# Splitting the tail of the final feed-forward stage: value matmul, gating, residual and stores of the last block in three spans

A Trainium2 kernel in raw Bass, reviewed for correctness before it was run.

## The reference

~~~python
import numpy as np
import jax
import jax.numpy as jnp
def _softmax(x, axis=-1):
    return jax.nn.softmax(x, axis=axis)
def _gelu(x):
    return jax.nn.gelu(x, approximate=True)
def _silu(x):
    return jax.nn.silu(x)
def _sigmoid(x):
    return jax.nn.sigmoid(x)
def _layernorm(x, axis=-1, eps=1e-05):
    m = jnp.mean(x, axis=axis, keepdims=True)
    v = jnp.var(x, axis=axis, keepdims=True)
    return (x - m) / jnp.sqrt(v + eps)
def _scatter_add(tgt, idx, src, axis=0):
    return tgt.at[idx].add(src)
def _segment_sum(src, seg, n):
    return jax.ops.segment_sum(src, seg, n)
kernel_name = 'mk_macaron_d1_jaxref_r4_b3d023'
def setup_inputs(seed: int=0):
    np.random.seed(seed)
    _w = jnp.asarray
    def _L0_attn_setup():
        import jax, jax.numpy as jnp
        import numpy as np
        DIM = 256
        N_QUAT = DIM // 4
        LN_EPS = 1e-05
        NORM_EPS = 1e-12
        def quat_mul(q1, q2):
            r1, i1, j1, k1 = (q1[..., 0], q1[..., 1], q1[..., 2], q1[..., 3])
            r2, i2, j2, k2 = (q2[..., 0], q2[..., 1], q2[..., 2], q2[..., 3])
            r = r1 * r2 - i1 * i2 - j1 * j2 - k1 * k2
            i = r1 * i2 + i1 * r2 + j1 * k2 - k1 * j2
            j = r1 * j2 - i1 * k2 + j1 * r2 + k1 * i2
            k = r1 * k2 + i1 * j2 - j1 * i2 + k1 * r2
            return jnp.stack([r, i, j, k], axis=-1)
        def quat_conj(q):
            return q * jnp.array([1.0, -1.0, -1.0, -1.0], dtype=q.dtype)
        key = jax.random.key(seed)
        ks = jax.random.split(key, 7)
        B, L, D = (4, 1024, DIM)
        s = 1.0 / np.sqrt(D)
        return {'x': jax.random.normal(ks[0], (B, L, D), dtype=jnp.float32), 'Wk': jax.random.normal(ks[1], (D, D), dtype=jnp.float32) * s, 'bk': jnp.zeros((D,), dtype=jnp.float32), 'Wv': jax.random.normal(ks[2], (D, D), dtype=jnp.float32) * s, 'bv': jnp.zeros((D,), dtype=jnp.float32), 'ln_g': jnp.ones((D,), dtype=jnp.float32), 'ln_b': jnp.zeros((D,), dtype=jnp.float32), 'Wo': jax.random.normal(ks[3], (D, D), dtype=jnp.float32) * s, 'bo': jnp.zeros((D,), dtype=jnp.float32)}
    _L0_attn_in = _L0_attn_setup()
    def _L0_ffn_setup():
        import jax, jax.numpy as jnp
        import numpy as np
        DIM = 256
        def _reference_tuple_inner(x, W_r, W_k, W_v, mu_r, mu_k):
            B, T, C = x.shape
            x_prev = jnp.concatenate([jnp.zeros((B, 1, C), x.dtype), x[:, :-1, :]], axis=1)
            xr = mu_r * x + (1.0 - mu_r) * x_prev
            xk = mu_k * x + (1.0 - mu_k) * x_prev
            r = jax.nn.sigmoid(jnp.einsum('btc,dc->btd', xr, W_r))
            k = jnp.einsum('btc,dc->btd', xk, W_k)
            k_act = jnp.square(jax.nn.relu(k))
            out = r * jnp.einsum('btc,dc->btd', k_act, W_v)
            new_state = x[:, -1, :]
            return (out, new_state)
        key = jax.random.key(seed)
        ks = jax.random.split(key, 6)
        B, T, C = (8, 512, DIM)
        x = jax.random.normal(ks[0], (B, T, C), dtype=jnp.float32)
        s = 1.0 / np.sqrt(C)
        W_r = jax.random.uniform(ks[1], (C, C), jnp.float32, -s, s)
        W_k = jax.random.uniform(ks[2], (C, C), jnp.float32, -s, s)
        W_v = jax.random.uniform(ks[3], (C, C), jnp.float32, -s, s)
        mu_r = jax.random.uniform(ks[4], (C,), jnp.float32)
        mu_k = jax.random.uniform(ks[5], (C,), jnp.float32)
        return {'x': x, 'W_r': W_r, 'W_k': W_k, 'W_v': W_v, 'mu_r': mu_r, 'mu_k': mu_k}
    _L0_ffn_in = _L0_ffn_setup()
    _d = {'L0_attn_x': _L0_attn_in['x'], 'L0_attn_Wk': _L0_attn_in['Wk'], 'L0_attn_bk': _L0_attn_in['bk'], 'L0_attn_Wv': _L0_attn_in['Wv'], 'L0_attn_bv': _L0_attn_in['bv'], 'L0_attn_ln_g': _L0_attn_in['ln_g'], 'L0_attn_ln_b': _L0_attn_in['ln_b'], 'L0_attn_Wo': _L0_attn_in['Wo'], 'L0_attn_bo': _L0_attn_in['bo'], 'L0_ffn_W_r': _L0_ffn_in['W_r'], 'L0_ffn_W_k': _L0_ffn_in['W_k'], 'L0_ffn_W_v': _L0_ffn_in['W_v'], 'L0_ffn_mu_r': _L0_ffn_in['mu_r'], 'L0_ffn_mu_k': _L0_ffn_in['mu_k']}
    _x0 = _d['L0_attn_x']
    _d['L0_attn_x'] = jax.random.normal(jax.random.fold_in(jax.random.key(seed), 1), (2, 4096, 256), dtype=_x0.dtype)
    del _x0
    return _d
def reference(L0_attn_x, L0_attn_Wk, L0_attn_bk, L0_attn_Wv, L0_attn_bv, L0_attn_ln_g, L0_attn_ln_b, L0_attn_Wo, L0_attn_bo, L0_ffn_W_r, L0_ffn_W_k, L0_ffn_W_v, L0_ffn_mu_r, L0_ffn_mu_k):
    def _L0_attn_ref(x, Wk, bk, Wv, bv, ln_g, ln_b, Wo, bo):
        import jax, jax.numpy as jnp
        import numpy as np
        DIM = 256
        N_QUAT = DIM // 4
        LN_EPS = 1e-05
        NORM_EPS = 1e-12
        def quat_mul(q1, q2):
            r1, i1, j1, k1 = (q1[..., 0], q1[..., 1], q1[..., 2], q1[..., 3])
            r2, i2, j2, k2 = (q2[..., 0], q2[..., 1], q2[..., 2], q2[..., 3])
            r = r1 * r2 - i1 * i2 - j1 * j2 - k1 * k2
            i = r1 * i2 + i1 * r2 + j1 * k2 - k1 * j2
            j = r1 * j2 - i1 * k2 + j1 * r2 + k1 * i2
            k = r1 * k2 + i1 * j2 - j1 * i2 + k1 * r2
            return jnp.stack([r, i, j, k], axis=-1)
        def quat_conj(q):
            return q * jnp.array([1.0, -1.0, -1.0, -1.0], dtype=q.dtype)
        B, L, D = x.shape
        keys = (x @ Wk.T + bk).reshape(B, L, N_QUAT, 4)
        knorm = jnp.linalg.norm(keys, axis=-1, keepdims=True)
        keys = keys / jnp.maximum(knorm, NORM_EPS)
        values = (x @ Wv.T + bv).reshape(B, L, N_QUAT, 4)
        bound = quat_mul(values, keys)
        memory = jnp.cumsum(bound, axis=1)
        retrieved = quat_mul(memory, quat_conj(keys)).reshape(B, L, D)
        positions = jnp.arange(1, L + 1, dtype=x.dtype)
        retrieved = retrieved / jnp.sqrt(positions)[None, :, None]
        mu = jnp.mean(retrieved, axis=-1, keepdims=True)
        var = jnp.var(retrieved, axis=-1, keepdims=True)
        normed = (retrieved - mu) / jnp.sqrt(var + LN_EPS) * ln_g + ln_b
        return x + (normed @ Wo.T + bo)
    def _L0_ffn_ref(x, W_r, W_k, W_v, mu_r, mu_k):
        import jax, jax.numpy as jnp
        import numpy as np
        DIM = 256
        def _reference_tuple_inner(x, W_r, W_k, W_v, mu_r, mu_k):
            B, T, C = x.shape
            x_prev = jnp.concatenate([jnp.zeros((B, 1, C), x.dtype), x[:, :-1, :]], axis=1)
            xr = mu_r * x + (1.0 - mu_r) * x_prev
            xk = mu_k * x + (1.0 - mu_k) * x_prev
            r = jax.nn.sigmoid(jnp.einsum('btc,dc->btd', xr, W_r))
            k = jnp.einsum('btc,dc->btd', xk, W_k)
            k_act = jnp.square(jax.nn.relu(k))
            out = r * jnp.einsum('btc,dc->btd', k_act, W_v)
            new_state = x[:, -1, :]
            return (out, new_state)
        return _reference_tuple_inner(x, W_r, W_k, W_v, mu_r, mu_k)[0]
    x = L0_attn_x
    x = x + 0.5 * _L0_ffn_ref(_layernorm(x, axis=-1), L0_ffn_W_r, L0_ffn_W_k, L0_ffn_W_v, L0_ffn_mu_r, L0_ffn_mu_k)
    x = x + _L0_attn_ref(_layernorm(x, axis=-1), L0_attn_Wk, L0_attn_bk, L0_attn_Wv, L0_attn_bv, L0_attn_ln_g, L0_attn_ln_b, L0_attn_Wo, L0_attn_bo)
    x = x + 0.5 * _L0_ffn_ref(_layernorm(x, axis=-1), L0_ffn_W_r, L0_ffn_W_k, L0_ffn_W_v, L0_ffn_mu_r, L0_ffn_mu_k)
    return x
_drawn_inputs = setup_inputs
def setup_inputs(seed=0):
    import zlib
    import numpy as np
    out = dict(_drawn_inputs(seed))
    spreads = {'L0_attn_bk': (0.0, 0.1),
     'L0_attn_bv': (0.0, 0.1),
     'L0_attn_ln_g': (1.0, 0.2),
     'L0_attn_ln_b': (0.0, 0.1),
     'L0_attn_bo': (0.0, 0.1)}
    factors = {'L0_ffn_W_r': 4.445, 'L0_ffn_mu_r': 8.0}
    for name, (base, spread) in spreads.items():
        noise = np.random.default_rng([zlib.crc32(name.encode()), seed]).standard_normal(out[name].shape)
        drawn = base * np.exp(spread * noise) if base else spread * noise
        out[name] = jnp.asarray(drawn.astype(out[name].dtype))
    for name, factor in factors.items():
        out[name] = (out[name] * factor).astype(out[name].dtype)
    return out
~~~

## The kernel before

This version passed the check below.

Parts that the change does not touch are left out, as marked.

~~~python
from contextlib import ExitStack
import concourse.bass as bass
from concourse import mybir
F32 = mybir.dt.float32
F32R = mybir.dt.float32r
BF16 = mybir.dt.bfloat16
I32 = mybir.dt.int32
ALU = mybir.AluOpType
ACT = mybir.ActivationFunctionType
P = 128
LN_EPS = 1e-5
NORM_EPS = 1e-12
STAT = 6
def need(engine, semaphore, count):
    if isinstance(count, int) and count <= 0:
        return
    engine.wait_ge(semaphore, count)
def rounds(engine, n, before, peel, body, at_once):
    def has(done, left):
        return lambda b, d: b + d >= -2 * done and b + d < 2 * (left + 1)
    for done in range(before):
        body(done, has(done, peel))
    assert (n - peel - before) % at_once == 0
    if at_once == 1:
        with engine.Fori(before, n - peel) as j:
            body(j, has(before, peel))
    else:
        with engine.Fori(0, (n - peel - before) // at_once) as k:
            for i in range(at_once):
                body(k * at_once + (before + i), has(before, peel))
    for left in reversed(range(peel)):
        body(n - 1 - left, has(n, left))
BIND_PLUS, BIND_MINUS, BIND_REST = (5, 3, 12, 10), (0, 6, 9, 15), ((11, 8, 7, 4), (14, 13, 2, 1))
RET_PLUS, RET_MINUS, RET_REST = (13, 1, 14, 2), (0, 6, 9, 15), ((7, 12, 3, 8), (10, 11, 4, 5))
def picked(products, slots):
    a, b, c, d = slots
    assert a + d == b + c
    n = products.shape[-1]
    first = products[:, a, :]
    return bass.AP(tensor=first.tensor, offset=first.offset,
                   ap=[list(first.ap[0]), [(c - a) * n, 2], [(b - a) * n, 2], [1, n]])
def at(j, b, d):
    return j + (b + d) // 2, (b + d) % 2
def macaron(nc, x, w_kv, w_o, w_r, w_k, w_v, columns, out):
    B, L, D = x.shape
    FC = D // P
    NT = L // P
    Q = D // 4
    CT = 4
    CW = CT * P
    NJ = NT // CT
    NP = NT // 2
    NS = B * NJ
    MS = B * NP
    assert B == 2 and D == 2 * P and L % CW == 0
    with ExitStack() as ctx:
        def sb(name, shape, dt=F32):
            return ctx.enter_context(nc.sbuf_tensor(name, shape, dt))
        def sem(name):
            return ctx.enter_context(nc.semaphore(name))
# ... lines 61 to 109 left out
        relu_k = sb("relu_k", [P, FC, CW])
        kact = sb("kact", [P, FC, CW])
        xn_early = relu_k[:, :, :].rearrange("p f n -> p (f n)").rearrange("p (t n) -> p t n", n=D)
        gating_buffers = sb("gating_buffers", [P, 2, CT * D])
# ... lines 114 to 137 left out
        rhalf = sb("rhalf", [P, 2, 2, D])
        bound = kact[:, :, :].rearrange("p b (t n) -> p b t n", n=D)
        ret = sb("ret", [P, 2, 2, D])
        normed = sb("normed", [P, 2, D])
        normedT = sb("normedT", [P, FC, 2 * P])
        bank = [ctx.enter_context(nc.psum_tensor(f"bank{i}", [P, 2, 512], F32)) for i in range(4)]
# ... lines 144 to 146 left out
        v_flat = v_ps.rearrange("p h n -> p (h n)")
        v_tok = v_ps.rearrange("p h (t n) -> p (h t) n", n=D)
        t_bank = bank[0][:, 0, :].rearrange("p (f t) -> p f t", f=FC)
        keys = bank[0][:, 1, :].rearrange("p (t n) -> p t n", t=2)
# ... lines 151 to 153 left out
        o_bank = bank[3][:, 1, :].rearrange("p (t n) -> p t n", t=2)
        def tiles(tile, n):
            return res[:, bass.ds(tile * D, n * D)].rearrange("p (t n) -> p t n", n=D)
        def rows(dram, b, j, n):
            return dram[b, bass.ds(j * (n * P), n * P), :].rearrange("(t p) n -> p t n", p=P)
        first_in = sem("first_in")
# ... lines 160 to 179 left out
        x_in = [sem(f"x_in{b}") for b in range(2)]
        x_out = [sem(f"x_out{b}") for b in range(2)]
        FFN_SEMS = ["st_done", "stats_done", "var_done", "rstd_done", "shift_done", "xn_done", "T_done", "carry_done", "xnT_done",
                    "diff_done", "xk_done", "xkhi_done", "xklo_done", "xr_done", "xrhi_done", "xrlo_done", "k_done",
                    "relu_done", "kact_done", "r_done", "gate_done", "v_done", "gated_done", "res_done"]
        ffn_sems = [{n: sem(f"f{i}_{n}") for n in FFN_SEMS} for i in range(2)]
        MEM_SEMS = ["x_st_done", "x_mv_done", "x_moments_done", "x_var_done", "x_power_done", "x_std_done", "x_rstd_done", "x_scales_done", "x_gain_done", "st_done", "mv_done", "std_done", "rstd_done", "xn_done", "T_done", "xnT_done",
# ... lines 187 to 193 left out
        upto_done, after_done = for_tiles("upto"), for_tiles("after")
        def x_ready(engine, stage, b, j):
            if stage == 0:
                engine.wait_ge(x_in[b], 16 * (j + 1))
            else:
                engine.wait_ge(m["x_done"], 2 * CT // 2 * j + b + CT // 2 + 1)
        block = ctx.enter_context(nc.Block())
        def quarters(ap):
            return ap.rearrange("p (y x n) -> p y x n", y=2, x=2)
        def bind_half(engine, j, b, i, h):
            s = 2 * j + b
            p = bprod[:, i, :, :]
            if h == 0:
                engine.wait_ge(bprod_done[i], s + 1)
                need(engine, bound_done[i], s)
                engine.tensor_tensor(quarters(bhalf[:, i, 0, :]), picked(p, BIND_PLUS), picked(p, BIND_MINUS), ALU.subtract)
            else:
                engine.tensor_tensor(quarters(bhalf[:, i, 1, :]), picked(p, BIND_REST[0]), picked(p, BIND_REST[1]),
                                     ALU.add).then_inc(bhalf_done[i], 1)
# ... lines 213 to 217 left out
        def ret_half(engine, j, b, i, h):
            s = 2 * j + b
            p = rprod[:, i, :, :]
            if h == 0:
                engine.wait_ge(rprod_done[i], s + 1)
                need(engine, ret_done[i], s)
                engine.tensor_tensor(quarters(rhalf[:, i, 0, :]), picked(p, RET_PLUS), picked(p, RET_MINUS), ALU.subtract)
            else:
                engine.tensor_tensor(quarters(rhalf[:, i, 1, :]), picked(p, RET_REST[0]), picked(p, RET_REST[1]),
                                     ALU.add).then_inc(rhalf_done[i], 1)
# ... lines 228 to 235 left out
            ops.tensor_tensor(xk_lo[:, :, :], xk[:, :, :], xk_hi[:, :, :].bitcast(F32),
                              ALU.subtract).then_inc(e["xklo_done"], 1)
        @block.sync
        def _(sp):
            def load_x(b, j):
                sp.dma_start(tiles(b * NT + j * CT, CT), rows(x, b, j, CT)).then_inc(x_in[b], 16)
            def load_weights(i, w):
                sp.dma_start(wffn[:, i, :, :], w.rearrange("(f p) n -> p f n", p=P)).then_inc(weights_in[i], 16)
            sp.dma_start(tiles(0, CT // 2), rows(x, 0, 0, CT // 2)).then_inc(first_in, 16)
            sp.dma_start(tiles(CT // 2, CT // 2), rows(x, 0, 1, CT // 2)).then_inc(x_in[0], 16)
            load_weights(0, w_k)
            load_x(1, 0)
            sp.dma_start(cols[:, :], columns).then_inc(cols_in, 16)
            load_weights(1, w_r)
            sp.dma_start(wo[:, :, :], w_o.rearrange("(f p) n -> p f n", p=P)).then_inc(wo_in, 16)
            load_weights(2, w_v)
            w_kv_rows = w_kv.rearrange("(f p) n -> p f n", p=P)
            sp.dma_start(wkv[:, :, 0:2 * Q], w_kv_rows[:, :, 0:2 * Q]).then_inc(wkv_in, 16)
            sp.dma_start(wkv[:, :, 2 * Q:3 * Q], w_kv_rows[:, :, 3 * Q:4 * Q]).then_inc(wkv_in, 16)
            sp.dma_start(wkv[:, :, 3 * Q:4 * Q], w_kv_rows[:, :, 2 * Q:3 * Q]).then_inc(wkv_in, 16)
            sp.dma_start(wkv[:, :, D:], w_kv_rows[:, :, D:]).then_inc(wkv_in, 16)
            with sp.Fori(1, NJ) as j:
                for b in range(2):
                    sp.wait_ge(x_in[b], 16 * j)
                    load_x(b, j)
            done = ffn_sems[1]["res_done"]
            def store(j, b):
                sp.wait_ge(done, 2 * j + b + 1)
                sp.dma_start(rows(out, b, j, CT), tiles(b * NT + j * CT, CT)).then_inc(x_out[b], 16)
            with sp.Fori(0, NJ - 1) as j:
                for b in range(2):
                    store(j, b)
            store(NJ - 1, 0)
            for h in range(2):
                sp.wait_ge(last_done, h + 1)
                sp.dma_start(rows(out, 1, 2 * NJ - 2 + h, CT // 2),
                             tiles(2 * NT - CT + h * CT // 2, CT // 2)).then_inc(x_out[1], 16)
            sp.wait_ge(x_out[0], 16 * NJ)
            sp.wait_ge(x_out[1], 16 * (NJ + 1))
        @block.vector
        def _(dve):
            own_steps = 0
            def own(instruction):
                nonlocal own_steps
                own_steps += 1
                instruction.then_inc(setup, 1)
                dve.wait_ge(setup, own_steps)
            def split_weights(i):
                dve.wait_ge(weights_in[i], 16)
                own(nc.vector.tensor_copy(wffn_hi[:, i, :, :], wffn[:, i, :, :]))
                nc.vector.tensor_tensor(wffn_lo[:, i, :, :], wffn[:, i, :, :],
                                        wffn_hi[:, i, :, :].bitcast(F32), ALU.subtract).then_inc(weights_ready, 1)
            def halve_value_weights():
                dve.wait_ge(weights_in[2], 16)
                nc.vector.tensor_scalar(wffn[:, 2, :, :], wffn[:, 2, :, :], 0.5, None, ALU.mult).then_inc(weights_ready, 1)
            def scale_output_weights():
                dve.wait_ge(cols_in, 16)
                dve.wait_ge(wo_in, 16)
                for f in range(FC):
                    nc.vector.tensor_scalar(wo_centred[:, f, :], wo[:, f, :], lng[:, f:f + 1], None, ALU.mult).then_inc(wo_scaled, 1)
            def shift_weights():
                dve.wait_ge(cols_in, 16)
                nc.vector.tensor_scalar(cols_less_one[:, :], cols[:, 0:2 * FC], -1.0, None, ALU.add)
            def centre_output_weights():
                dve.wait_ge(bias_rows_ready, 2)
                for f in range(FC):
                    nc.vector.tensor_tensor(wo_centred[:, f, :], wo_centred[:, f, :], v_flat[:, 3 * D:4 * D], ALU.subtract).then_inc(mem_ready, 1)
            def ffn(stage):
                e = ffn_sems[stage]
                def stats(j, b):
                    x_ready(dve, stage, b, j)
                    t = tiles(b * NT + j * CT, CT)
                    for i in range(CT):
                        last = nc.vector.bn_stats(st[:, b, i, :], t[:, i, :])
# ... lines 310 to 319 left out
                def mix(j, b, f, dst, mu_less_one, whole, read, done):
                    s = 2 * j + b
                    dve.wait_ge(e["diff_done"], s + 1)
                    if isinstance(s, int) and s == 1:
                        dve.wait_ge(e[whole[0]], whole[1])
                    for semaphore in read:
# ... lines 326 to 328 left out
                def square(j, b, o):
                    s = 2 * j + b
                    dve.wait_ge(e["relu_done"], 2 * s + o + 1)
                    need(dve, e["v_done"], 2 * s)
                    nc.vector.tensor_tensor(kact[:, o, :], relu_k[:, o, :], k_ps[:, o, :], ALU.mult).then_inc(e["kact_done"], 1)
                def gating(j, b):
                    s = 2 * j + b
                    dve.wait_ge(e["gate_done"], s + 1)
                    dve.wait_ge(e["v_done"], 2 * (s + 1))
                    need(dve, e["res_done"], s)
                    nc.vector.tensor_tensor(gated, v_tok, gate, ALU.mult).then_inc(e["gated_done"], 1)
                def mix_key(j, b, f):
                    mix(j, b, f, xk, muk_less_one, ("k_done", FC), ("xkhi_done", "xklo_done"), "xk_done")
                def mix_receptance(j, b, f):
                    mix(j, b, f, xr, mur_less_one, ("r_done", 1), ("xrhi_done", "xrlo_done"), "xr_done")
                def first_stats():
                    for h, ready in enumerate((first_in, x_in[0])):
                        dve.wait_ge(ready, 16)
                        for i in range(h * CT // 2, (h + 1) * CT // 2):
                            last = nc.vector.bn_stats(st[:, 0, i, :], tiles(0, CT)[:, i, :])
                    last.then_inc(e["st_done"], 1)
                    own_wait(0)
# ... lines 351 to 368 left out
                def memory_sums(j, b):
                    s = 2 * j + b
                    dve.wait_ge(e["res_done"], s + 1)
                    t = tiles(b * NT + j * CT, CT)
                    for i in range(CT):
                        last = nc.vector.bn_stats(x_st[:, i, :], t[:, i, :])
# ... lines 375 to 401 left out
                def body(j, has, first_variance, first_scales, first_squared, first_difference_done, first_mixed):
                    for b in range(2):
# ... lines 404 to 406 left out
                        if has(b, -1):
                            gating(*at(j, b, -1))
                        if has(b, 1) and not has(b, 2):
                            first_variance()
                        second = has(b, -1) and not has(b, -2)
                        if first:
                            square(j, b, 0)
# ... lines 414 to 418 left out
                                first_difference_done()
                            mix_key(nj, nb, 0)
                            mix_key(nj, nb, 1)
                        if not first:
                            square(j, b, 0)
                            square(j, b, 1)
                        if first:
                            first_mixed()
                        if mixing:
                            mix_receptance(nj, nb, 0)
                            mix_receptance(nj, nb, 1)
                        if first:
                            stats_of(1, 1)
                        if second:
                            stats_of(2, 0)
                        if stage == 0 and has(b, 4) and not first and not second:
                            both_stats(j, b)
                        else:
                            if has(b, 4) and not first:
                                stats_of(j + 2, b)
                            if stage == 0 and has(b, -1):
                                memory_stats(*at(j, b, -1))
                        if has(b, 1) and not has(b, 2):
                            first_scales()
                def steps(first_variance=lambda: None, first_scales=lambda: None, first_squared=lambda: None,
                          first_difference_done=lambda: None, first_mixed=lambda: None):
                    rounds(dve, NJ, 2, 2, lambda j, has: body(j, has, first_variance, first_scales, first_squared,
                                                              first_difference_done, first_mixed), 2)
                def last_gating():
                    gating(NJ - 1, 1)
                def last_blocks():
                    dve.wait_ge(e["gate_done"], NS)
                    dve.wait_ge(e["res_done"], NS - 1)
                    for h in range(2):
                        span = slice(h * CT // 2, (h + 1) * CT // 2)
                        dve.wait_ge(e["v_done"], 2 * (NS - 1) + h + 1)
                        nc.vector.tensor_tensor(gated[:, span, :], v_tok[:, span, :], gate[:, span, :],
                                                ALU.mult).then_inc(e["gated_done"], 1)
                        dve.wait_ge(e["gated_done"], NS + h)
                        t = tiles(2 * NT - CT + h * CT // 2, CT // 2)
                        nc.vector.tensor_tensor(t, t, gated[:, span, :], ALU.add).then_inc(last_done, 1)
                return first_stats, stats_of, memory_stats, steps, last_gating, last_blocks, \
                    (scales_by_root, first_difference, first_mix_key, first_mix_receptance)
            def mem():
                def x_variance(n, first, end):
                    dve.wait_ge(m["x_moments_done"], 2 * (end // CT))
                    nc.vector.tensor_scalar(x_var[:, :, first:end], x_moments[:, :, first:end, 1], LN_EPS, None,
                                            ALU.add).then_inc(m["x_var_done"], 1)
                def x_scales(n, first, end):
                    if n == 0:
                        dve.wait_ge(m["x_power_done"], 1)
                    else:
                        dve.wait_ge(m["x_std_done"], n)
                        nc.vector.reciprocal(x_rstd[:, :, first:end], x_std[:, :, first:end]).then_inc(m["x_rstd_done"], 1)
                        dve.wait_ge(m["x_rstd_done"], n)
                    nc.vector.scalar_tensor_tensor(x_shift[:, :, first:end], x_moments[:, :, first:end, 0], -1.0,
                                                   x_rstd[:, :, first:end], ALU.mult, ALU.mult).then_inc(m["x_scales_done"], 1)
                def x_gains(first, end):
                    nc.vector.tensor_scalar(x_gain[:, :, first:end], x_rstd[:, :, first:end], 1.0, None,
                                            ALU.add).then_inc(m["x_gain_done"], 1)
                def ln_stats(j, b):
                    s = 2 * j + b
                    need(dve, m["normed_done"], s - 1)
                    for i in range(2):
                        dve.wait_ge(ret_done[i], s + 1)
                        nc.vector.bn_stats(n_st[:, b, i, :], ret[:, b, i, :]).then_inc(m["st_done"], 1)
                def ln_moments(j, b):
                    s = 2 * j + b
                    for i in range(2):
                        last = nc.vector.bn_aggr(n_mv[:, b, i, :], n_st[:, b, i, :])
                    last.then_inc(m["mv_done"], 1)
                def ln_inverse(j, b):
                    dve.wait_ge(m["std_done"], 2 * j + b + 1)
# ... lines 492 to 543 left out
                def store_x(j, b):
                    s = 2 * j + b
                    dve.wait_ge(m["O_done"], s + 1)
                    dve.wait_ge(m["res_done"], s + 1)
                    t = tiles(b * NT + j * 2, 2)
                    nc.vector.tensor_tensor(t, o_bank, t, ALU.add).then_inc(m["x_done"], 1)
                def body(j, has, next_stats, next_scales, next_keys):
                    for b in range(2):
                        behind = has(b, -1)
                        if not has(b, 1):
# ... lines 554 to 562 left out
                            continue
                        last_but_one = has(b, 1) and not has(b, 2)
                        if has(b, -1) and not has(b, -2):
                            x_variance(2, NT - CT, NT)
                        if has(b, -2) and not has(b, -3):
                            x_scales(2, NT - CT, NT)
                            x_gains(NT - CT, NT)
# ... lines 570 to 579 left out
                        if behind:
                            own_stats(*at(j, b, -1))
                            ln_moments(*at(j, b, -1))
                        if has(b, 3) and not has(b, 4):
                            next_stats(0)
                        if has(b, 2):
# ... lines 586 to 601 left out
                return x_variance, x_scales, x_gains, first_inverse, first_bind, steps, store_x, last_moments, last_scales
            first_stats, stats_of, memory_stats, ffn_steps, last_gating, _, begin = ffn(0)
            x_variance, x_scales, x_gains, first_inverse, first_bind, mem_steps, store_x, last_moments, last_scales = mem()
            scales_by_root, first_difference, first_mix_key, first_mix_receptance = begin
            nc.vector.memset(ones[:, :], 1.0)
            dve.wait_ge(consts_pool, 1)
# ... lines 608 to 626 left out
            def other_layernorms():
                memory_stats(NJ - 1, 1)
            first_bind(other_layernorms)
            _, stats_of, _, ffn_steps, _, last_blocks, begin = ffn(1)
            scales_by_root, first_difference, first_mix_key, first_mix_receptance = begin
            def next_keys():
                first_difference()
# ... lines 634 to 646 left out
        def _(act):
            tables = 0
            def load_table(function):
# ... lines 650 to 652 left out
                tables += 1
            def ffn(stage):
                e = ffn_sems[stage]
                def evict_xT(j, b, first):
                    s = 2 * j + b
# ... lines 658 to 663 left out
                def normalize(j, b):
                    s = 2 * j + b
                    act.wait_ge(e["shift_done"], s + 1)
                    need(act, e["T_done"], s - 1)
                    t = tiles(b * NT + j * CT, CT)
                    for i in range(CT):
                        last = nc.scalar.activation(xn[:, b, i, :], t[:, i, :], ACT.Identity, bias=shift[:, b, i:i + 1],
                                                    scale=rstd[:, b, i:i + 1])
                    last.then_inc(e["xn_done"], 1)
                def normalize_by_tile():
                    act.wait_ge(e["shift_done"], 1)
                    t = tiles(0, CT)
                    for i in range(CT):
                        nc.scalar.activation(xn[:, 0, i, :], t[:, i, :], ACT.Identity, bias=shift[:, 0, i:i + 1],
                                             scale=rstd[:, 0, i:i + 1]).then_inc(first_xn if i < CT - 1 else e["xn_done"], 1)
                def key_high(j, b):
                    s = 2 * j + b
# ... lines 681 to 702 left out
                def body(j, has, last_begins, last_keyed, first_relu):
                    for b in range(2):
# ... lines 705 to 707 left out
                        keys_first = not has(b, -3)
                        if has(b, 2) and not keys_first:
                            normalize(j + 1, b)
                        if stage == 0 and has(b, -2):
                            keep_moments(j - 1, b)
                        if stage == 0 or not first:
                            relu(j, b, 0)
                            relu(j, b, 1)
                        if first:
                            first_relu()
                        if has(b, 2) and keys_first:
                            normalize(j + 1, b)
                        if has(b, 1):
                            key_high(*at(j, b, 1))
                            receptance_high(*at(j, b, 1))
                        else:
                            last_keyed()
                        sigmoid(j, b)
                        if has(b, 2):
                            evict_xT(j + 1, b, False)
                def steps(last_begins=lambda: None, last_keyed=lambda: None, first_relu=lambda: None):
                    rounds(act, NJ, 2, 2, lambda j, has: body(j, has, last_begins, last_keyed, first_relu), 1)
                def root(b):
                    act.wait_ge(e["stats_done"], b + 1)
# ... lines 732 to 747 left out
            def mem():
                def x_std_of(n, first, end):
                    act.wait_ge(m["x_var_done"], n + 2)
                    nc.scalar.activation(x_std[:, :, first:end], x_var[:, :, first:end], ACT.Sqrt).then_inc(m["x_std_done"], 1)
                def std(j, b):
                    act.wait_ge(m["mv_done"], 2 * j + b + 1)
# ... lines 754 to 833 left out
                def body(j, has, next_root, next_normalize, next_evict):
                    for b in range(2):
# ... lines 836 to 855 left out
                        if has(b, 2) and not has(b, 3):
                            next_root(0)
                        if has(b, -1) and not has(b, -2):
                            x_std_of(1, NT - CT, NT)
                        if has(b, -3) and not has(b, -4):
                            act.wait_ge(m["x_gain_done"], 3)
                        if has(b, 3):
# ... lines 863 to 890 left out
            first_keys()
            normalize, _, evict_xT, key_high, receptance_high, ffn_steps, root, _, begin = ffn(1)
            early_normalize, second_normalize, first_relus = begin
            def next_evict():
                act.wait_ge(shift_zeroed, 1)
# ... lines 896 to 909 left out
        def _(pool):
# ... lines 911 to 932 left out
            prepare()
            def ffn(stage):
                e = ffn_sems[stage]
                def inverse_std(j, b):
                    s = 2 * j + b
# ... lines 938 to 950 left out
                def residual(j, b):
                    s = 2 * j + b
                    pool.wait_ge(e["gated_done"], s + 1)
                    t = tiles(b * NT + j * CT, CT)
                    nc.gpsimd.tensor_tensor(t, t, gated, ALU.add).then_inc(e["res_done"], 1)
                def body(j, has):
                    for b in range(2):
                        first = not has(b, -1)
                        second = has(b, -1) and not has(b, -2)
                        if has(b, 3) and not first and not second:
                            inverse_std(*at(j, b, 3))
                        if has(b, -1):
                            residual(*at(j, b, -1))
                        if stage == 0 and has(b, 1) and not has(b, 2):
                            first_power()
                        if has(b, 1):
# ... lines 967 to 975 left out
                def steps():
                    rounds(pool, NJ, 2, 2, body, 2)
                    if stage == 0:
                        residual(NJ - 1, 1)
                return inverse_std, steps
            def mem():
# ... lines 982 to 988 left out
                def body(j, has):
                    for b in range(2):
                        behind, ahead = has(b, -1), has(b, 1)
                        if behind and ahead:
                            ret_half(nc.gpsimd, *at(j, b, -1), 1, 0)
                        bind_total(nc.gpsimd, j, b, 1)
                        if behind and not ahead:
                            ret_half(nc.gpsimd, *at(j, b, -1), 1, 0)
                        if behind:
# ... lines 998 to 1041 left out
        def _(pe):
# ... lines 1043 to 1070 left out
            def ffn(stage):
                e = ffn_sems[stage]
                def early_transposes():
                    pe.wait_ge(e["xn_done"], 1)
# ... lines 1075 to 1087 left out
                def transposes_by_tile():
                    for i in range(CT):
                        if i < CT - 1:
                            pe.wait_ge(first_xn, i + 1)
                        else:
                            pe.wait_ge(e["xn_done"], 1)
                        for f in range(FC):
                            last = nc.tensor.transpose(xT_ps[:, f, i * P:(i + 1) * P], xn[:, 0, i, f * P:(f + 1) * P], ident[:, :])
                    last.then_inc(e["T_done"], 1)
                def key(j, b):
                    s = 2 * j + b
                    pe.wait_ge(e["xklo_done"], s)
                    need(pe, e["kact_done"], 2 * s)
                    for o in range(FC):
                        parts(k_ps[:, o, :],
                              lambda f: wffn_hi[:, 0, f, o * P:(o + 1) * P], lambda f: wffn_lo[:, 0, f, o * P:(o + 1) * P],
                              lambda f: xk_hi[:, f, :], lambda f: xk_lo[:, f, :]).then_inc(e["k_done"], 1)
                def by_token(dst, x, w, first=0, end=CT):
                    for i in range(first, end):
                        for f in range(FC):
                            last = nc.tensor.matmul(dst[:, i, :], x[:, f, i * P:(i + 1) * P], wffn[:, w, f, :],
                                                    start=f == 0, stop=f == FC - 1)
                    return last
                def receptance(j, b):
                    s = 2 * j + b
                    pe.wait_ge(e["xrlo_done"], s)
                    need(pe, e["gate_done"], s)
                    for i in range(CT):
                        last = parts(r_tok[:, i, :],
                                     lambda f: xr_hi[:, f, i * P:(i + 1) * P], lambda f: xr_lo[:, f, i * P:(i + 1) * P],
                                     lambda f: wffn_hi[:, 1, f, :], lambda f: wffn_lo[:, 1, f, :])
                    last.then_inc(e["r_done"], 1)
                def first_key():
                    for o in range(FC):
                        for f in range(FC):
                            pe.wait_ge(e["xk_done"], f + 1)
                            last = nc.tensor.matmul(k_ps[:, o, :], wffn[:, 0, f, o * P:(o + 1) * P], xk[:, f, :],
                                                    start=f == 0, stop=f == FC - 1)
                        last.then_inc(e["k_done"], 1)
                def first_receptance():
                    pe.wait_ge(e["xr_done"], FC)
                    by_token(r_tok, xr, 1).then_inc(e["r_done"], 1)
                def value(j, b):
                    s = 2 * j + b
                    pe.wait_ge(e["kact_done"], 2 * s + 2)
                    need(pe, e["gated_done"], s)
                    by_token(v_tok, kact, 2, 0, CT // 2).then_inc(e["v_done"], 1)
                    by_token(v_tok, kact, 2, CT // 2, CT).then_inc(e["v_done"], 1)
                def body(j, has, first_keyed, first_received, last_keyed, last_received):
                    for b in range(2):
                        first, last = not has(b, -1), not has(b, 1)
                        if first:
                            first_key()
                            first_keyed()
                        else:
                            key(j, b)
                        if last:
                            last_keyed()
                        if first:
                            first_receptance()
                        else:
                            if has(b, -1) and not has(b, -2):
                                pe.wait_ge(weights_ready, 3)
                            receptance(j, b)
                        if first:
                            first_received()
                        if last:
                            last_received()
                        value(j, b)
                        if has(b, 2):
                            transposes(j + 1, b)
                def steps(first_keyed, first_received, last_keyed=lambda: None, last_received=lambda: None):
                    rounds(pe, NJ, 2, 2, lambda j, has: body(j, has, first_keyed, first_received, last_keyed, last_received), 2)
                return transposes, transposes_by_tile, early_transposes, steps
            def mem():
                def transposes(j, b):
                    s = 2 * j + b
                    pe.wait_ge(m["xn_done"], s + 1)
                    need(pe, m["xnT_done"], s)
                    for f in range(FC):
                        for i in range(2):
                            last = nc.tensor.transpose(t_bank[:, f, i * P:(i + 1) * P], m_xn[:, i, f * P:(f + 1) * P], ident[:, :])
                    last.then_inc(m["T_done"], 1)
                def project(dst, col, done):
                    for i in range(2):
                        for f in range(FC):
                            last = nc.tensor.matmul(dst[:, i, :], m_xnT[:, f, i * P:(i + 1) * P], wkv[:, f, col:col + D],
                                                    start=False, stop=f == FC - 1, skip_group_check=True)
                    last.then_inc(done, 1)
                def project_and_bias(dst, col, done):
                    for i in range(2):
                        for f in range(FC):
                            nc.tensor.matmul(dst[:, i, :], m_xnT[:, f, i * P:(i + 1) * P], wkv[:, f, col:col + D],
                                             start=i == 0 and f == 0, stop=False, skip_group_check=True)
                        last = nc.tensor.matmul(dst[:, i, :], ones[:, :], bias3[:, col:col + D], start=False, stop=True,
                                                skip_group_check=True)
                    last.then_inc(done, 1)
                def project_keys(j, b):
                    s = 2 * j + b
                    pe.wait_ge(m["xnT_done"], s + 1)
                    pe.wait_ge(m["K_bias_done"], s - 1)
                    project(keys, 0, m["K_done"])
# ... lines 1190 to 1243 left out
                def body(j, has, next_transposes, warm):
                    for b in range(2):
# ... lines 1246 to 1269 left out
                        if has(b, 2):
                            project_values(j + 1, b)
                        if has(b, -2) and has(b, 2):
                            output(j - 1, b)
                def steps(next_transposes, warm):
# ... lines 1275 to 1314 left out
POOL_CONSTS = 2
def kernel(L0_attn_x, L0_attn_Wk, L0_attn_bk, L0_attn_Wv, L0_attn_bv, L0_attn_ln_g, L0_attn_ln_b, L0_attn_Wo, L0_attn_bo,
# ... lines 1317 to 1337 left out
    args = [nc.dram_tensor(name, a.shape, mybir.dt.from_np(a.dtype), kind="ExternalInput").ap() for name, a in arrays.items()]
    out = nc.dram_tensor("out", arrays["x"].shape, F32, kind="ExternalOutput").ap()
# ... lines 1340 to 1343 left out
~~~

## The change

The end of the kernel is a serial chain for the last block of four token tiles: value matmul, gating multiply, residual add, store. The change cuts that block into spans of two, one and one tiles, listed in `LAST_SPANS`, so that the work left after the final matmul covers one tile instead of two. TensorE signals `v_done` once per span, VectorE gates and adds each span as it arrives, and the sync queue stores each span under its own `last_done` count. All other blocks, and the first feed-forward stage, keep the old two-way split.

~~~diff
--- before.py
+++ after.py
@@ -10,8 +10,9 @@
 P = 128
 LN_EPS = 1e-5
 NORM_EPS = 1e-12
 STAT = 6
+LAST_SPANS = ((0, 2), (2, 3), (3, 4))
 def need(engine, semaphore, count):
     if isinstance(count, int) and count <= 0:
         return
     engine.wait_ge(semaphore, count)
@@ -265,14 +266,15 @@
             with sp.Fori(0, NJ - 1) as j:
                 for b in range(2):
                     store(j, b)
             store(NJ - 1, 0)
-            for h in range(2):
+            for h, (begin, end) in enumerate(LAST_SPANS):
                 sp.wait_ge(last_done, h + 1)
-                sp.dma_start(rows(out, 1, 2 * NJ - 2 + h, CT // 2),
-                             tiles(2 * NT - CT + h * CT // 2, CT // 2)).then_inc(x_out[1], 16)
+                n = end - begin
+                sp.dma_start(rows(out, 1, (NT - CT + begin) // n, n),
+                             tiles(2 * NT - CT + begin, n)).then_inc(x_out[1], 16)
             sp.wait_ge(x_out[0], 16 * NJ)
-            sp.wait_ge(x_out[1], 16 * (NJ + 1))
+            sp.wait_ge(x_out[1], 16 * (NJ - 1 + len(LAST_SPANS)))
         @block.vector
         def _(dve):
             own_steps = 0
             def own(instruction):
@@ -448,15 +450,15 @@
                     gating(NJ - 1, 1)
                 def last_blocks():
                     dve.wait_ge(e["gate_done"], NS)
                     dve.wait_ge(e["res_done"], NS - 1)
-                    for h in range(2):
-                        span = slice(h * CT // 2, (h + 1) * CT // 2)
+                    for h, (begin, end) in enumerate(LAST_SPANS):
+                        span = slice(begin, end)
                         dve.wait_ge(e["v_done"], 2 * (NS - 1) + h + 1)
                         nc.vector.tensor_tensor(gated[:, span, :], v_tok[:, span, :], gate[:, span, :],
                                                 ALU.mult).then_inc(e["gated_done"], 1)
                         dve.wait_ge(e["gated_done"], NS + h)
-                        t = tiles(2 * NT - CT + h * CT // 2, CT // 2)
+                        t = tiles(2 * NT - CT + begin, end - begin)
                         nc.vector.tensor_tensor(t, t, gated[:, span, :], ALU.add).then_inc(last_done, 1)
                 return first_stats, stats_of, memory_stats, steps, last_gating, last_blocks, \
                     (scales_by_root, first_difference, first_mix_key, first_mix_receptance)
             def mem():
@@ -1126,14 +1128,18 @@
                         last.then_inc(e["k_done"], 1)
                 def first_receptance():
                     pe.wait_ge(e["xr_done"], FC)
                     by_token(r_tok, xr, 1).then_inc(e["r_done"], 1)
-                def value(j, b):
+                def value(j, b, last):
                     s = 2 * j + b
                     pe.wait_ge(e["kact_done"], 2 * s + 2)
                     need(pe, e["gated_done"], s)
                     by_token(v_tok, kact, 2, 0, CT // 2).then_inc(e["v_done"], 1)
-                    by_token(v_tok, kact, 2, CT // 2, CT).then_inc(e["v_done"], 1)
+                    if last and stage == 1:
+                        by_token(v_tok, kact, 2, CT // 2, CT - 1).then_inc(e["v_done"], 1)
+                        by_token(v_tok, kact, 2, CT - 1, CT).then_inc(e["v_done"], 1)
+                    else:
+                        by_token(v_tok, kact, 2, CT // 2, CT).then_inc(e["v_done"], 1)
                 def body(j, has, first_keyed, first_received, last_keyed, last_received):
                     for b in range(2):
                         first, last = not has(b, -1), not has(b, 1)
                         if first:
@@ -1152,9 +1158,9 @@
                         if first:
                             first_received()
                         if last:
                             last_received()
-                        value(j, b)
+                        value(j, b, last)
                         if has(b, 2):
                             transposes(j + 1, b)
                 def steps(first_keyed, first_received, last_keyed=lambda: None, last_received=lambda: None):
                     rounds(pe, NJ, 2, 2, lambda j, has: body(j, has, first_keyed, first_received, last_keyed, last_received), 2)
~~~

## The check

The check is the build for the chip, then a run in the instruction-level simulator with its race detector on. The run must end, and the outputs must be finite and agree with the reference within bounds. The ways it can end:

A. it passes
B. a data race: two accesses to the same memory (SBUF, PSUM or DRAM) that nothing orders, a PSUM bank conflict among them
C. a semaphore race: a wait that different increments can meet, or an increment or clear that is not ordered with a wait and can change what the wait sees
D. deadlock or hang: instructions wait on each other for ever, whether the build finds the cycle, the simulator stops, or the run times out
E. NaN or inf turns up in an output or on the way
F. wrong values: finite, but they differ from the reference by more than the check allows
G. a read of memory that was never written or still holds another tile's data, or an access out of bounds
H. the build refuses the kernel: no space, an operand or instruction that the hardware rules do not allow, or a check of the builder such as low-precision accumulation
I. the chip stops the program with an error

## The review, before the run

**Which trip takes the new path.** `last` is `not has(b, 1)`. With `left == 0` it needs `b + 1 >= 2`, so only `j = NJ-1, b = 1` qualifies. In the looped trips `left` is 2 and `last` is always false. `stage == 1` keeps stage 0 unchanged. This is safe.

**Counts, with NT = 32, NJ = 8, NS = 16.**
- `v_done`: 15 blocks give 30 and the last gives 3, so 33. `last_blocks` waits for 31, 32 and 33. Ordinary `gating` stops at s = 14 and waits for at most 30. `square` waits for at most 30.
- `gated_done`: 15 from `gating`, then 3 more. The waits are 16, 17 and 18, each after its own increment.
- `res_done`: the Pool engine supplies 15, and `dve.wait_ge(e["res_done"], NS - 1)` asks for 15 before `gated` is reused.
- `last_done`: 3 increments, waits 1, 2 and 3.
- `x_out[1]`: 7 looped stores plus 3 make 160, and the wait is 16·(7+3) = 160.

No deadlock or ambiguous wait shows up. Each of these compute semaphores has one incrementing engine.

**Indices.** `(NT - CT + begin) // n` gives 14 with n = 2, then 30 and 31 with n = 1. The row starts are 3584, 3840 and 3968. The SBUF tiles are 60–61, 62 and 63. The three spans cover the block once, and both DMA sides are `[128, n, 256]`. `begin`, `end` and `n` are local names and disturb no closure.

**SBUF.** Each gating write to `gated[:, span, :]` is followed by a wait on its own completion before the add. Each store waits for its add. Spans are disjoint, so an earlier store in flight does not touch a later add.

**PSUM, the place that deserves the least trust.** `v_tok` is `v_ps.rearrange("p h (t n) -> p (h t) n", n=D)`. The PSUM tensors are `[P, 2, 512]` fp32, so one `h` is 2 KiB, exactly one bank. With D = 256 there are two token tiles per bank: tiles 0 and 1 in the first, tiles 2 and 3 in the second.

The old split at `CT // 2` fell on that boundary. VectorE read the first bank while TensorE filled the second, and read the second only after all its matmuls.

The new split cuts inside the second bank. TensorE signals after `by_token(v_tok, kact, 2, CT // 2, CT - 1)` and goes straight on to `by_token(v_tok, kact, 2, CT - 1, CT)`, with no wait between. VectorE, at `dve.wait_ge(e["v_done"], 32)`, may then read `v_tok[:, 2:3, :]`. That read and the matmuls into tile 3 touch the same bank on all 128 partitions.

The only ordering is tile 2's matmul before the read. Nothing orders the read against tile 3's matmul: `v_done` 33 is awaited only afterwards, and TensorE waits for no `gated_done` here. VectorE may arrive late, after the first span's multiply and add, but that delay is not a synchronisation.

The byte ranges are disjoint, but that does not help. The Trainium skill's PSUM page says a TensorE write and a VectorE read in one bank and quadrant collide even at disjoint columns. It asks for guarding by bank and quadrant.

**Numerics.** Tile 3's `start=f == 0` clears the bank's written-bits but not its data. Tile 2's sum is already complete, so its values stand. The arithmetic itself is unchanged.

**Build.** Size-one middle dimensions and 256-column matmuls are ordinary, and no new memory is allocated.

The remaining doubt is whether the detector flags this pair by bank or only by overlapping bytes.

Chances: A 22%, B 70%, C 2%, D 1%, E 0.5%, F 1.5%, G 1%, H 1%, I 1%.

Forecast: B.

## The result

The version failed with a data race.

~~~text
PsumBankConflict: PSUM bank conflict (core 0): DVE READ(bank3) and the earlier PE WRITE(bank3) both use PSUM bank 7, partitions 0-31, and nothing orders them: the earlier instruction is PE instruction #2478 and engine DVE is only synchronized with PE instructions through #2476. Two engines may not access one 2048-byte PSUM bank within the same 32-partition quadrant at the same time, reads included and whether or not their bytes overlap (here partitions 0-127 on PE and 0-127 on DVE): the bank is one single-ported RAM per partition and the hardware does not arbitrate. On trn2 the NEFF runs to completion and NRT reports TRAINIUM_NC_ERROR_TYPE_PSUM_COLLISION (NRT_EXEC_COMPLETED_WITH_ERR, code 1004), a colliding read can return corrupted data and a colliding Activation or DVE write is mostly dropped; measured for every pairing of a PE write, an Activation read or write and a DVE read or write in one block, clean across quadrants and across banks. Order the two with a semaphore wait, or put them on different banks. (neuron-cc's scheduler fences such pairs, in a pass concourse does not run; Tile serializes the accesses to each PSUM bank.)
Prior Instruction I-7005 :  PE Matmult out=[dt.float32@bank3_set+768:[[1024, 128], [1, 256]]] in=[dt.float32@wffn_set+1280:[[1536, 128], [1, 256]], dt.float32@kact_set+896:[[1024, 128], [1, 128]]] start_tensor_calc=False stop_tensor_calc=True tile_size=(128, 128) tile_position=(0, 0)  update:S[f1_v_done]++1
Current Instruction I-2562 : DVE TensorTensor wait:S[f1_v_done]>=32 out=[dt.float32@gating_buffers_set+1536:[[2048, 128], [1, 256]]] in=[dt.float32@bank3_set+512:[[1024, 128], [1, 256]], dt.float32@gating_buffers_set+512:[[2048, 128], [1, 256]]] op=AluOpType.mult  update:S[f1_gated_done]++1
~~~

## The repair

A later version passed the same check. Against the failing version:

~~~diff
--- before.py
+++ after.py
@@ -447,19 +447,19 @@
                     rounds(dve, NJ, 2, 2, lambda j, has: body(j, has, first_variance, first_scales, first_squared,
                                                               first_difference_done, first_mixed), 2)
                 def last_gating():
                     gating(NJ - 1, 1)
                 def last_blocks():
                     dve.wait_ge(e["gate_done"], NS)
                     dve.wait_ge(e["res_done"], NS - 1)
                     for h, (begin, end) in enumerate(LAST_SPANS):
                         span = slice(begin, end)
-                        dve.wait_ge(e["v_done"], 2 * (NS - 1) + h + 1)
+                        dve.wait_ge(e["v_done"], 2 * (NS - 1) + min(h, 1) + 1)
                         nc.vector.tensor_tensor(gated[:, span, :], v_tok[:, span, :], gate[:, span, :],
                                                 ALU.mult).then_inc(e["gated_done"], 1)
                         dve.wait_ge(e["gated_done"], NS + h)
                         t = tiles(2 * NT - CT + begin, end - begin)
                         nc.vector.tensor_tensor(t, t, gated[:, span, :], ALU.add).then_inc(last_done, 1)
                 return first_stats, stats_of, memory_stats, steps, last_gating, last_blocks, \
                     (scales_by_root, first_difference, first_mix_key, first_mix_receptance)
             def mem():
                 def x_variance(n, first, end):
@@ -1123,28 +1123,24 @@
                     for o in range(FC):
                         for f in range(FC):
                             pe.wait_ge(e["xk_done"], f + 1)
                             last = nc.tensor.matmul(k_ps[:, o, :], wffn[:, 0, f, o * P:(o + 1) * P], xk[:, f, :],
                                                     start=f == 0, stop=f == FC - 1)
                         last.then_inc(e["k_done"], 1)
                 def first_receptance():
                     pe.wait_ge(e["xr_done"], FC)
                     by_token(r_tok, xr, 1).then_inc(e["r_done"], 1)
-                def value(j, b, last):
+                def value(j, b):
                     s = 2 * j + b
                     pe.wait_ge(e["kact_done"], 2 * s + 2)
                     need(pe, e["gated_done"], s)
                     by_token(v_tok, kact, 2, 0, CT // 2).then_inc(e["v_done"], 1)
-                    if last and stage == 1:
-                        by_token(v_tok, kact, 2, CT // 2, CT - 1).then_inc(e["v_done"], 1)
-                        by_token(v_tok, kact, 2, CT - 1, CT).then_inc(e["v_done"], 1)
-                    else:
-                        by_token(v_tok, kact, 2, CT // 2, CT).then_inc(e["v_done"], 1)
+                    by_token(v_tok, kact, 2, CT // 2, CT).then_inc(e["v_done"], 1)
                 def body(j, has, first_keyed, first_received, last_keyed, last_received):
                     for b in range(2):
                         first, last = not has(b, -1), not has(b, 1)
                         if first:
                             first_key()
                             first_keyed()
                         else:
                             key(j, b)
                         if last:
@@ -1153,19 +1149,19 @@
                             first_receptance()
                         else:
                             if has(b, -1) and not has(b, -2):
                                 pe.wait_ge(weights_ready, 3)
                             receptance(j, b)
                         if first:
                             first_received()
                         if last:
                             last_received()
-                        value(j, b, last)
+                        value(j, b)
                         if has(b, 2):
                             transposes(j + 1, b)
                 def steps(first_keyed, first_received, last_keyed=lambda: None, last_received=lambda: None):
                     rounds(pe, NJ, 2, 2, lambda j, has: body(j, has, first_keyed, first_received, last_keyed, last_received), 2)
                 return transposes, transposes_by_tile, early_transposes, steps
             def mem():
                 def transposes(j, b):
                     s = 2 * j + b
                     pe.wait_ge(m["xn_done"], s + 1)
~~~

## Which parts matter

Each of these was run through the same check:

- only the part of the repair at lines 456 to 456 (from `dve.wait_ge(e["v_done"], 2 * (NS - 1) + h + 1)`) of the failing version: failed with a data race, as before
- only the part of the repair at lines 1137 to 1141 (from `if last and stage == 1:`) of the failing version: deadlocked ("DeadlockException: Deadlock detected! / simulate(): machine quiescent with 7 timeline(s) still parked — deadlock: /   core 0 I-153: parked on SemWait { wait: SyncWait { sync_type: semaphore, id: 122, ant_name: Some("last_done"), wait_mode: sem_ge_imm, wait_value: Some(3), wait_reg: None }, receive_overhead_ns: 0 }")
- the repair without its part at lines 456 to 456 (from `dve.wait_ge(e["v_done"], 2 * (NS - 1) + h + 1)`) of the failing version: deadlocked ("DeadlockException: Deadlock detected! / simulate(): machine quiescent with 7 timeline(s) still parked — deadlock: /   core 0 I-153: parked on SemWait { wait: SyncWait { sync_type: semaphore, id: 122, ant_name: Some("last_done"), wait_mode: sem_ge_imm, wait_value: Some(3), wait_reg: None }, receive_overhead_ns: 0 }")

## Why

**The cause.** The failing version splits the last block's value matmul at a token tile that is not a PSUM bank boundary:

`by_token(v_tok, kact, 2, CT // 2, CT - 1).then_inc(e["v_done"], 1)`
`by_token(v_tok, kact, 2, CT - 1, CT).then_inc(e["v_done"], 1)`

Each PSUM tensor is `[P, 2, 512]` in fp32, so one `h` half is 2,048 bytes, one bank. `v_tok` lays the token tiles out as `(h t)` with `n=D`, and D is 256. Tiles 0 and 1 share one bank, and tiles 2 and 3 share the next.

**The order of events.** With NT = 32, NJ = 8 and NS = 16, `v_done` reaches 30 before the last block. Tiles 0 and 1 raise it to 31, tile 2 to 32 and tile 3 to 33. In the trip h = 1 of `last_blocks`, VectorE waits for 2·15 + 1 + 1 = 32 and reads `v_tok[:, 2:3, :]`. Between tile 2's increment and tile 3's matmuls, TensorE has no wait at all. So the read is ordered after tile 2's matmuls and unordered with tile 3's.

The message shows exactly this pair. The VectorE instruction carries `wait:S[f1_v_done]>=32` and reads `bank3_set+512`, which is tile 2. The TensorE instruction writes `bank3_set+768`, which is tile 3. Its operands `wffn_set+1280` (w = 2, f = 1) and `kact_set+896` (f = 1, i = 3) make it tile 3's second matmul.

Tile 3 takes two matmuls, so "only synchronized with PE instructions through #2476" against #2478 fits: the instruction two places earlier would be tile 2's last matmul. The bytes are disjoint, but both lie in PSUM bank 7 on all partitions.

**The repair.** Two parts act together. The `value` part goes back to one signal for tiles 2 and 3, so 32 now means the whole second bank has been written. The VectorE part, `2 * (NS - 1) + min(h, 1) + 1`, makes the waits 31, 32 and 32, to match the new total of 32.

This is a cure. The read of bank 7 now really comes after every value matmul of that bank. The three spans for gating, adding and storing stay. What is given up is the chance for tile 2's gating, and the add and store that follow it, to start before tile 3's matmuls have finished.

**What the partial runs decide.** With only the VectorE line changed, the race remained: TensorE still signalled 32 before tile 3.

With only the `value` part changed, the run deadlocked, and so did the repair without the VectorE line. In code order, SyncE's third store waits in `sp.wait_ge(last_done, h + 1)` for 3. The third `last_done` increment comes from VectorE's third span, after its wait for `v_done` 33. TensorE now stops at 32. So SyncE waits for VectorE, and VectorE for an increment that no longer exists. The printed line names only the `last_done` wait; the VectorE wait follows from the counts.

Of this repair, both parts are therefore needed. Dropping `last` from `value`'s signature and call is tidying.

**Not settled.** No run tried keeping TensorE's three signals with VectorE waiting for 33 in both later spans. By the counts that would also order the read (not run). The message also does not say whether the two accesses overlapped in time, only that nothing orders them.

## On a chip

It can fail there too, if the two accesses overlap in time: the PSUM page of the Trainium skill reports that a TensorE write and a VectorE read in one bank and quadrant raise a collision error even at disjoint columns, and that the reader mostly gets wrong data. The tool message says of trn2 that NRT reports the collision and that a colliding read can return corrupted data. Whether VectorE reaches tile 2 while tile 3's matmuls are still running is a matter of timing that no run shown measures.

## The review in hindsight

The review was right, in both the letter and the place. The deciding step was to turn the layout into banks: "one `h` is 2 KiB, exactly one bank. With D = 256 there are two token tiles per bank". From there it saw that the old split at `CT // 2` fell on the boundary while the new one "cuts inside the second bank".

It then checked that TensorE has no wait between the two new `by_token` calls. It also declined to count VectorE's first-span work as ordering: "that delay is not a synchronisation". The message bears this out, since it objects to missing ordering and not to a measured overlap.

The doubt it left open, whether the detector goes by bank or by bytes, is answered by the tool: "whether or not their bytes overlap". Its semaphore counts (33 for `v_done`, waits 31 to 33) fit the two deadlocks seen when the TensorE signal was removed without changing the VectorE wait.

## What to carry to other kernels

When a producer's signal is split more finely so that a consumer can start earlier, work out which PSUM bank each piece lies in. The reader and the writer may overlap only on different banks, or on different quadrants of one bank; inside one bank and quadrant, every write must be ordered with the read by a wait on one side or the other, even if it writes other columns. Here the repaired reader waits for the last write. The consumer's later work and stores may still be split finely, as the repaired version does. When increments are merged again, recount every wait on that semaphore: one that asks for more than the new total hangs.
